# A change to a kernel

A Trainium2 kernel in raw Bass. Each change is traced through the code before it is run; then its result is given, and at the end why.

## The inputs

From the reference program:

~~~python
kernel_name = 'mk_prb_d1_jaxref_r8_18a394'
~~~

The reference program's inputs, by name, type and shape:

~~~text
L0_attn_x: float32 [8, 512, 128]
L0_attn_c_attn_w: float32 [384, 128]
L0_attn_c_attn_b: float32 [384]
L0_attn_q2l_w: float32 [32, 8]
L0_attn_q2l_b: float32 [32]
L0_attn_kv2l_w: float32 [32, 8]
L0_attn_kv2l_b: float32 [32]
L0_attn_l2o_w: float32 [8, 32]
L0_attn_l2o_b: float32 [8]
L0_attn_wqk_w: float32 [32, 32]
L0_attn_wqk_b: float32 [32]
L0_attn_cproj_w: float32 [128, 128]
L0_attn_cproj_b: float32 [128]
L0_ffn_router_w: float32 [7, 128]
L0_ffn_routing_bias: float32 [7]
L0_ffn_sw1: float32 [352, 128]
L0_ffn_sw2: float32 [128, 352]
L0_ffn_sw3: float32 [352, 128]
L0_ffn_ew1: float32 [7, 352, 128]
L0_ffn_ew2: float32 [7, 128, 352]
L0_ffn_ew3: float32 [7, 352, 128]
~~~

## The kernel

This version passes the check below. Parts that the changes do not touch are left out, as marked.

~~~python
import numpy as np
import concourse.bass as bass
from concourse import mybir
from contextlib import ExitStack
F32 = mybir.dt.float32
F32R = mybir.dt.float32r
BF16 = mybir.dt.bfloat16
I32 = mybir.dt.int32
U32 = mybir.dt.uint32
ALU = mybir.AluOpType
ACT = mybir.ActivationFunctionType
AX = mybir.AxisListType
B, T, C = 8, 512, 128
H = 16
HD = C // H
L = 32
I = 352
E = 7
P = 128
N = B * T
NT = N // P
HG = P // L
G_PER_PAIR = H // HG
PAIRS = B // 2
PT = 2 * T
QT = T // P
STEPS = PAIRS * H
GROUPS = STEPS // HG
SLOTS = 5
SBANKS = 3
KROWS = 3 * L
SROWS = KROWS + 2
VW = HD + 1
VB = H + 2
PW = [T - P * j for j in range(QT)]
PCOLS = T + P
IC = [P, P, I - 2 * P]
TC = 512
TT = TC // P
CHUNKS = N // TC
CW = C + 2
YRING = 4
ETILES = NT + E - 1
ETABLE = ETILES + 2
# ... lines 45 to 50 stand in the diff
def columns(**widths):
    at, out = 0, {}
    for name, w in widths.items():
        out[name] = slice(at, at + w)
        at += w
    return out, at
EARLY, EARLY_W = columns(ident=P, wvr=VB * HD)
# ... lines 58 to 60 left out
LATE, LATE_W = columns(cosr=T, sinr=T, mask=T, wqk=P, wqk_b=1, lat_b=4)
def packed(table, width, **parts):
    out = np.zeros((P, width), np.float32)
    for name, where in table.items():
        part = np.asarray(parts[name], np.float32)
# ... lines 66 to 71 left out
def shape_constants():
# ... lines 73 to 82 left out
    return {
# ... lines 84 to 93 left out
        "tileno": np.broadcast_to(np.arange(ETABLE, dtype=np.float32), (P, ETABLE)),
    }
def build(nc, d, out):
    ctx = ExitStack()
    with ctx:
        def keep(name, shape, dt):
# ... lines 100 to 114 stand in the diff
                return attn_stack.enter_context(nc.sbuf_tensor(name, shape, dt))
            late = sb("late", [P, LATE_W], F32)
# ... lines 117 to 126 stand in the diff
        def sb(name, shape, dt):
            return tmp.enter_context(nc.sbuf_tensor(name, shape, dt))
        x = sb("x", [P, XRING, TT, C], F32)
        xn = sb("xn", [P, NT, CW], F32)
# ... lines 131 to 165 left out
        before, cnt, nt_e, end_e, off_e = (sb(name, [P, E], F32) for name in ("before", "cnt", "nt_e", "end_e",
                                                                             "off_e"))
        tot = pr
        tk1, tk2, tq1, tq2 = (dkq[:, kind, 1, :].bitcast(F32) for kind in range(4))
        ident, wvr = early[:, EARLY["ident"]], early[:, EARLY["wvr"]]
# ... lines 171 to 219 left out
        XT, VBK, HB, QB, SY, FB = bank[0:2], bank[2:4], bank[0:4], bank[4:6], bank[6], bank[7]
        X3 = d["x"].rearrange("(t p) c -> p t c", p=P)
        with nc.Block() as block:
            @block.sync
            def _(sp):
                for s, i in enumerate(ORDER):
                    if s >= XRING:
                        sp.wait_ge(xn_ready, TT * (s - XRING + 1))
                        sp.wait_ge(stats_ready, s - XRING + 1)
                    sp.dma_start(x[:, i % XRING, :, :], X3[:, TT * i:TT * (i + 1), :]).then_inc(x_in[i], 16)
                    if s == XRING - 1:
                        sp.dma_start(shared[:], d["shared"]).then_inc(shared_in, 16)
                sp.dma_start(wl2_raw[:], d["wl2"]).then_inc(wl2_in, 16)
                sp.dma_start(late[:], d["late"]).then_inc(late_in, 16)
                def store_base(c):
                    sp.wait_ge(so_added, c + 1)
                    sp.dma_start(out[TC * c:TC * (c + 1), :].rearrange("(t p) c -> p t c", p=P),
                                 x[:, c % XRING, :, :]).then_inc(base_out[c % XRING], 16)
                def reload(c):
                    sp.wait_ge(base_out[c % XRING], 16)
                    sp.dma_start(x[:, c % XRING, :, :], X3[:, TT * c:TT * (c + 1), :]).then_inc(x_again[c % XRING], 16)
                for c in range(CHUNKS):
                    cols = slice(TC * c, TC * (c + 1))
                    sp.wait_ge(qk_high, 2 * c + 2)
                    sp.wait_ge(qk_low, 2 * c + 2)
                    if c == 2:
                        sp.wait_ge(latent_out, 64)
                    for hl, tile in enumerate((qkH, qkL)):
                        sp.dma_start(latent[hl, :, :, cols].rearrange("k c n -> c k n"), tile[:].bitcast(F32)
                                     ).then_inc(latent_out, 16)
                    if c == 2:
                        for G in range(2):
                            for r, hl in enumerate((0, 0, 1)):
                                sp.dma_start(stk[L * r:L * (r + 1), G, :, :].bitcast(F32),
                                             latent[hl, :, L * G:L * (G + 1), 0:PT].rearrange("k i n -> i k n")
                                             ).then_inc(stk_set, 16)
                    if c:
                        store_base(c - 1)
                    if 2 <= c < 2 + XRING:
                        reload(c - 2 + XRING)
                store_base(CHUNKS - 1)
                sp.wait_ge(latent_out, 32 * CHUNKS)
                for i in range(XRING):
                    sp.wait_ge(base_out[i], 32)
                sp.wait_ge(late_in, 16)
                sp.wait_ge(stk_set, 96)
# ... lines 266 to 450 left out
                def split_product(out_, wH, wL, aH, aL):
                    nc.tensor.matmul(out_, wH, aH, start=True, stop=False)
                    nc.tensor.matmul(out_, wH, aL, start=False, stop=False)
                    return nc.tensor.matmul(out_, wL, aH, start=False, stop=True)
# ... lines 455 to 528 left out
            def _(dve):
# ... lines 530 to 702 left out
                def shared_add(c):
# ... lines 704 to 706 left out
                    for t in range(TT * c, TT * (c + 1)):
                        row = x[:, c % XRING, t % TT, :]
                        last = nc.vector.scalar_tensor_tensor(row, SY[:, C * (t % TT):C * (t % TT + 1)],
# ... lines 710 to 713 left out
                for c in range(CHUNKS):
# ... lines 715 to 724 left out
                    shared_gate(c, 2)
                    rope(c, 2)
                    route(c, 3)
# ... lines 728 to 739 stand in the diff
    yT = sb("yT", [C, QT * P], F32)
    xres = sb("xres", [P, 2 * QT, C], F32)
    scratch = sb("scratch", [P, 2, T], BF16)
# ... lines 743 to 748 stand in the diff
    S = bank[0:SBANKS]
    ST = bank[SBANKS:SBANKS + 2]
    Y, PA, M = bank[5], bank[6], bank[7]
    MXT = M[0:2 * QT, 0:P]
    y_clear, ones_set = sem("y_clear"), sem("ones_set")
    stk_in = [sem(f"stk_in{i}") for i in range(2)]
    pa_ready, pa_used = sem("pa_ready"), sem("pa_used")
    k_added, q_added, kh_ready, kl_ready = sem("k_added"), sem("q_added"), sem("kh_ready"), sem("kl_ready")
    wq_ready, qh_ready, qf_ready, ql_ready = sem("wq_ready"), sem("qh_ready"), sem("qf_ready"), sem("ql_ready")
    filled = [sem(f"filled{i}") for i in range(SLOTS)]
    mx_in = [sem(f"mx_in{i}") for i in range(2)]
    s_ready, s_max = sem("s_ready"), sem("s_max")
    mxT_ready, mxT_high, mxT_copied = sem("mxT_ready"), sem("mxT_high"), sem("mxT_copied")
    st_ready, exp_done, cut_done, pv_done = sem("st_ready"), sem("exp_done"), sem("cut_done"), sem("pv_done")
# ... lines 763 to 768 stand in the diff
    def live(G):
        return 1 <= G < GROUPS
    def latent_product(n):
        if n % 2 == 0 and (n + 8) % HG == 0 and live((n + 8) // HG):
            return (n + 8) // HG, 0
        if n % 2 == 0 and (n + 6) % HG == 0 and live((n + 6) // HG):
            return (n + 6) // HG, 1
        return None, None
    def turn_part(n):
        pair, part = (n - 20) // H, (n - 20) % H
# ... lines 779 to 787 left out
    with nc.Block() as block:
        @block.sync
        def _(sp):
            for n in range(FIRST, LAST):
                m = n + 1
                if 0 <= m < STEPS:
                    sp.wait_ge(mxT_copied, m + 1)
                    for hl in range(2):
                        sp.dma_start(KQ[KROWS + hl:KROWS + hl + 1, 1, m % SLOTS, :].bitcast(F32),
                                     mxT[:, m % 2, hl, :].bitcast(F32)).then_inc(mx_in[m % 2], 16)
                m = n + 4
                if 0 <= m < STEPS:
                    g, h, slot = m // HG, m % HG, m % SLOTS
                    if h == 0 and g:
                        sp.wait_ge(kl_ready, 2 * g)
                        sp.wait_ge(qh_ready, 2 * g)
                        sp.wait_ge(ql_ready, 2 * g)
                    if m >= SLOTS:
                        sp.wait_ge(st_ready, 8 * (m - SLOTS) + 8)
                    rows = slice(L * h, L * (h + 1))
# ... lines 808 to 816 stand in the diff
                sp.dma_start(out[rows, :].rearrange("(p t) c -> p t c", t=QT),
                             xres[:, QT * half:QT * (half + 1), :]).then_inc(mixed_out, 16)
        @block.gpsimd
        def _(pool):
            nc.gpsimd.memset(KQ[KROWS:P, 0, :, :].bitcast(F32), -1.0).then_inc(ones_set, 1)
            pool.wait_ge(ones_set, 1)
            def add_k(G, f):
                half = slice(T * f, T * (f + 1))
                pool.wait_ge(pa_used, 8 * (G - 1) + 2 * f + 2)
                nc.gpsimd.tensor_tensor(tk1[:, half], tk1[:, half], tk2[:, half], ALU.add).then_inc(k_added, 1)
            def add_q(G, f):
                half = slice(T * f, T * (f + 1))
                pool.wait_ge(pa_used, 8 * (G - 1) + 4 + 2 * f + 2)
                nc.gpsimd.tensor_tensor(tq1[:, half], tq1[:, half], tq2[:, half], ALU.add).then_inc(q_added, 1)
            def low_k(G, f):
                half = slice(T * f, T * (f + 1))
                pool.wait_ge(kh_ready, 2 * (G - 1) + f + 1)
                nc.gpsimd.tensor_tensor(dkq[:, KL, G % 2, half], tk1[:, half], dkq[:, KH, G % 2, half].bitcast(F32),
                                        ALU.subtract).then_inc(kl_ready, 1)
            def low_q(G, f):
                half = slice(T * f, T * (f + 1))
                pool.wait_ge(qf_ready, 2 * (G - 1) + f + 1)
                nc.gpsimd.tensor_tensor(dkq[:, QL, G % 2, half], tq2[:, half], dkq[:, QH, G % 2, half].bitcast(F32),
# ... lines 840 to 853 stand in the diff
                        step = min(PW[slot], PCOLS - PW[slot])
                        diag = prob[:, n % 4, slot, 0:2 * step].rearrange("p (b k) -> p b k", b=2)[:, :, 0:P]
# ... lines 856 to 862 stand in the diff
                half = slice(T * f, T * (f + 1))
                act.wait_ge(k_added, 2 * (G - 1) + f + 1)
                if G >= 2 and f == 0:
                    for m in range(HG * (G - 2), HG * (G - 1)):
                        act.wait_ge(filled[m % SLOTS], 48 * (m // SLOTS + 1))
                nc.scalar.copy(dkq[:, KH, G % 2, half], tk1[:, half]).then_inc(kh_ready, 1)
            def load_latents(G, r):
                pair, g = G // G_PER_PAIR, G % G_PER_PAIR
                if G >= 3 and r == 0:
                    act.wait_ge(pa_ready, 8 * (G - 2))
# ... lines 873 to 882 stand in the diff
                    act.dma_start(out[PT * pair:PT * (pair + 1), :].rearrange("(f p t) c -> p f (t c)", f=2, t=QT),
                                 xres[:].rearrange("p (f t) c -> p f (t c)", f=2)).then_inc(mixed_out, 16)
                if n % H == 9 and 0 <= n < STEPS:
                    pair = n // H
                    if pair:
                        act.wait_ge(mixed_out, 16 * pair)
# ... lines 889 to 891 left out
                for i in range(8):
# ... lines 893 to 903 left out
                    if i == 0 and 0 <= m < STEPS:
# ... lines 905 to 907 left out
                        nc.scalar.copy(mxT[:, m % 2, 0, :], MXT).then_inc(mxT_high, 1)
                    pair = values_of(n)
                    if i == 7 and n % 2 == 1 and pair is not None:
                        act.wait_ge(pv_done, pair + 1)
                        if pair:
                            act.wait_ge(z_ready, pair)
                        nc.scalar.copy(ysb[:], Y[:]).then_inc(y_copied, 1)
                    pair, f = turn_part(n)
                    if i == 3 and pair is not None:
# ... lines 917 to 923 stand in the diff
                        half = slice(T * wf, T * (wf + 1))
                        act.wait_ge(wq_ready, 2 * (wG - 1) + wf + 1)
                        nc.scalar.activation(dkq[:, QH, wG % 2, half], M[:], ACT.Identity, bias=wqk_b
                                             ).then_inc(qh_ready, 1)
# ... lines 928 to 939 stand in the diff
            def m_free():
                for key, s in (("mx", mxT_copied), ("z", z_used), ("yt", ynT_copied), ("o", o_added),
                               ("wq", qf_ready)):
                    if issued[key]:
                        pe.wait_ge(s, issued[key])
            def value_round(pair, j, first, final):
                batches, head = 2 * pair // H, 2 * pair % H
                if first:
                    if pair:
                        pe.wait_ge(y_copied, pair)
# ... lines 950 to 953 left out
                for b in range(2):
                    cell, at = prob_at(b, j)
                    for hp in range(2):
                        q = 2 * b + hp
                        last = nc.tensor.matmul(Y[L * q:L * q + VW, c0:T],
# ... lines 959 to 961 left out
                if final:
                    last.then_inc(pv_done, 1)
            def project(G, part, ab):
                f = part % 2
                kd = 2 - 2 * (part // 2) + ab
                use = 8 * (G - 1) + 2 * part + ab
                if part == 0 and ab == 0 and G >= 2:
                    pe.wait_ge(stk_in[G % 2], 48 * (G // 2))
                if use:
# ... lines 971 to 978 stand in the diff
                        for b in range(2):
                            q = QT - 1 - key_tile(b, slot)
                            w = max(P * (q + 1), 2 * P)
                            k = 8 * m + 2 * slot + b
                            if slot == 0 and b == 0:
                                pe.wait_ge(filled[m % SLOTS], 48 * (m // SLOTS + 1))
                            if k >= SBANKS:
                                pe.wait_ge(s_max, k - SBANKS + 1)
# ... lines 987 to 1014 left out
                    if slot == 1 and pair is not None:
                        m_free()
                        for t in range(QT):
                            last = nc.tensor.transpose(M[:, P * t:P * (t + 1)], yn[:, pair % 2, QT * f + t, :], ident)
# ... lines 1019 to 1028 left out
                    if slot == 1 and pair is not None:
                        pe.wait_ge(y_copied, pair + 1)
                        m_free()
                        Z = M[:].rearrange("p (b q c) -> p q b c", b=2, q=QT)
                        for q in range(QT):
                            last = nc.tensor.transpose(Z[:, q], ysb[:, P * q:P * (q + 1)], ident)
                        last.then_inc(z_ready, 1)
                        issued["z"] += 1
                    pair, f = out_part(n)
# ... lines 1038 to 1044 stand in the diff
                    pair = values_of(n)
                    if (n % 2, slot) == (0, 1) and pair is not None:
                        value_round(pair, 2, True, False)
                    if (n % 2, slot) == (0, 3) and pair is not None:
                        value_round(pair, 3, False, False)
                    if (n % 2, slot) == (1, 0) and pair is not None:
# ... lines 1051 to 1071 stand in the diff
            def rope(G, part, ab):
                f = part % 2
                half = slice(T * f, T * (f + 1))
                t1, t2 = ((tk1, tk2), (tq1, tq2))[part // 2]
                kd = 2 - 2 * (part // 2) + ab
                if G > 1 and part // 2 == 0 and ab == 0:
                    dve.wait_ge(kl_ready, 2 * (G - 2) + f + 1)
                if G > 1 and part // 2 == 1 and ab == 0:
                    dve.wait_ge(wq_ready, 2 * (G - 2) + f + 1)
                    dve.wait_ge(ql_ready, 2 * (G - 2) + f + 1)
# ... lines 1082 to 1090 stand in the diff
                        q = QT - 1 - key_tile(b, i // 2)
                        w = P * (q + 1)
                        k = 8 * m + i
                        dve.wait_ge(s_ready, k + 1)
                        if k >= 2:
                            dve.wait_ge(s_max, k - 1)
# ... lines 1097 to 1108 left out
                    if i == 7 and pair is not None:
                        dve.wait_ge(out_ready, 2 * pair + f + 1)
                        dve.wait_ge(xres_in, 16 * (pair + 1))
                        rows = xres[:, QT * f:QT * (f + 1), :].rearrange("p t c -> p (t c)")
# ... lines 1113 to 1116 left out
                    if i == 5 and pair is not None:
                        Z = M[:].rearrange("p (t h c) -> p t h c", t=2 * QT, h=2)
# ... lines 1119 to 1121 left out
                        batches, head = 2 * pair // H, 2 * pair % H
                        if head == 0 and batches >= 2:
                            dve.wait_ge(ynT_ready, 2 * (batches - 1))
                        o = yn[:, batches % 2, :, HD * head:HD * (head + 2)].rearrange("p t (h d) -> p t h d", h=2)
# ... lines 1126 to 1309 stand in the diff
    for h in range(n):
        out[h * a:(h + 1) * a, h * b:(h + 1) * b] = w
    return out
def kernel(L0_attn_x, L0_attn_c_attn_w, L0_attn_c_attn_b, L0_attn_q2l_w, L0_attn_q2l_b, L0_attn_kv2l_w,
# ... lines 1314 to 1332 left out
    w13 = np.concatenate([a(L0_ffn_ew1), a(L0_ffn_ew3)], axis=1).transpose(2, 0, 1)
    w2 = np.zeros((E, 3 * P, C), np.float32)
    w2[:, :I] = a(L0_ffn_ew2).transpose(0, 2, 1)
    k = shape_constants()
    arrays = {
# ... lines 1338 to 1350 left out
        "wl2": np.tile(kinds, (3, 1, 1)),
# ... lines 1352 to 1363 left out
~~~

## The check

Each version is built for the chip and then run in the instruction-level simulator with its race detector on. The run must end, and the outputs must be finite and agree with the reference within bounds. A version can fail by a data race, a semaphore race, a deadlock, NaN or inf, wrong values, a read of memory that it has not written, or a refusal by the build. The simulator fills memory that was never written with NaN and refuses most reads of bytes that still belong to an earlier tile.

## Change 1, to the kernel above

~~~diff
--- before.py
+++ after.py
@@ -45,6 +45,8 @@
 MASKED = -3.0e38
 SCALE = float(L) ** -0.5
 FIRST, LAST = -7, STEPS + 4
+XL, XV = 5, 3
+XW = ETABLE // XL
 KH, KL, QH, QL = range(4)
 XRING = 4
 ORDER = list(range(XRING, CHUNKS)) + list(range(XRING))
@@ -100,15 +102,18 @@
             return ctx.enter_context(nc.sbuf_tensor(name, shape, dt))
         def sem(name):
             return ctx.enter_context(nc.semaphore(name))
+        def under(*parts):
+            with ExitStack() as below:
+                return [below.enter_context(nc.sbuf_tensor(*part)) for part in parts]
         bank = [ctx.enter_context(nc.psum_tensor(f"bank{i}", [P, 512], F32)) for i in range(8)]
         latent = nc.dram_tensor("latent", [2, 2, C, N], F32, kind="Internal").ap()
         sorted_x = nc.dram_tensor("sorted_x", [ETABLE * P, CW], F32, kind="Internal").ap()
         early = keep("early", [P, EARLY_W], F32)
         tile_expert = keep("tile_expert", [P, ETABLE], I32)
         const_row = keep("const_row", [P, C], F32)
+        w13, = under(("w13", [C, E, 2 * I], F32))
+        w13L, = under(("w13L", [C, E, 2 * I], F32R))
         dkq = keep("dkq", [P, 4, 2, PT], F32R)
-        w13 = dkq[:].rearrange("p k g n -> p (k g n)")[:, 0:E * 2 * I].bitcast(F32).rearrange("p (e i) -> p e i", e=E)
-        w13_in, mixed_out = sem("w13_in"), sem("mixed_out")
         attn_stack = ExitStack()
         with attn_stack:
             def sb(name, shape, dt):
@@ -117,10 +122,12 @@
             wout = sb("wout", [C, C], F32)
             wl2 = sb("wl2", [KROWS, 4, P], F32R)
             v_all = sb("v_all", [P, NT, VB, VW], F32)
+            w13H, w2 = under(("w13H", [C, E, 2 * I], F32R), ("w2", [P, E, 3, C], F32))
             stk = sb("stk", [KROWS, 2, 2, PT], F32R)
+            turns = [sb(name, [P, PT], F32) for name in ("tk1", "tk2", "tq1", "tq2")]
             prologue(nc, d, bank, sem, early, tile_expert, const_row, wout, wl2, v_all, late, stk, dkq, latent, sorted_x, out)
-            attention(nc, d, bank, sem, sb, early, late, wout, wl2, v_all, stk, dkq, w13, w13_in, mixed_out, latent, out)
-        experts(nc, d, bank, sem, early, w13, w13_in, mixed_out, tile_expert, const_row, sorted_x, out)
+            attention(nc, d, bank, sem, sb, early, late, wout, wl2, v_all, stk, turns, dkq, (w13, w13H, w13L, w2),
+                      latent, tile_expert, const_row, sorted_x, out, under)
 def prologue(nc, d, bank, sem, early, tile_expert, const_row, wout, wl2, v_all, late, stk, dkq, latent, sorted_x, out):
     tmp = ExitStack()
     with tmp:
@@ -728,12 +735,13 @@
                     if c:
                         shared_add(c - 1)
                 shared_add(CHUNKS - 1)
-def attention(nc, d, bank, sem, sb, early, late, wout, wl2, v_all, stk, dkq, w13, w13_in, mixed_out, latent, out):
+def attention(nc, d, bank, sem, sb, early, late, wout, wl2, v_all, stk, turns, dkq, expert_weights, latent, tile_expert,
+              const_row, sorted_x, out, under):
+    _, g1 = under(("before_g1", [P, (SLOTS - 1) * PT], F32), ("g1", [P, 2, I], F32))
+    _, gg = under(("before_gg", [P, (2 * SLOTS - 1) * PT], F32), ("gg", [P, 2, I], F32))
     KQ = sb("KQ", [P, 2, SLOTS, PT], F32R)
-    tk1 = sb("tk1", [P, PT], F32)
-    tk2 = sb("tk2", [P, PT], F32)
-    tq1 = sb("tq1", [P, PT], F32)
-    tq2 = sb("tq2", [P, PT], F32)
+    tk1, tk2, tq1, tq2 = turns
+    w13, w13H, w13L, w2 = expert_weights
     prob = sb("prob", [P, 4, QT, PCOLS], F32)
     ysb = sb("ysb", [P, T], F32)
     yn = sb("yn", [P, 2, 2 * QT, C], F32)
@@ -743,6 +751,16 @@
     mx = sb("mx", [P, 2, 2 * QT], F32)
     mxT = sb("mxT", [2 * QT, 2, 2, P], F32R)
     rz = sb("rz", [P, 2 * QT, 2], F32)
+    xs_late = sb("xs_late", [P, (XL - XV) * XW, CW], F32)
+    xsH = sb("xsH", [C, 2, P], F32R)
+    xsL = sb("xsL", [C, 2, P], F32R)
+    token = sb("token", [P, ETILES], U32)
+    ye = sb("ye", [P, YRING, C], F32)
+    old_v = v_all[:].rearrange("p t b w -> p (t b w)")
+    xs_early = old_v[:, 0:XV * XW * CW].rearrange("p (t c) -> p t c", c=CW)
+    gT = old_v[:, XV * XW * CW:XV * XW * CW + 6 * P].rearrange("p (s k t) -> p s k t", s=2, k=3)
+    def xs(t):
+        return xs_early[:, t] if t < XV * XW else xs_late[:, t - XV * XW]
     ident = early[:, EARLY["ident"]]
     cosr, sinr, mask = late[:, LATE["cosr"]], late[:, LATE["sinr"]], late[:, LATE["mask"]]
     wqk, wqk_b, lat_b = late[:, LATE["wqk"]], late[:, LATE["wqk_b"]], late[:, LATE["lat_b"]]
@@ -763,6 +781,16 @@
     y_copied, z_ready, rz_ready, z_used = sem("y_copied"), sem("z_ready"), sem("rz_ready"), sem("z_used")
     ynT_ready, ynT_copied, out_ready, o_added = sem("ynT_ready"), sem("ynT_copied"), sem("out_ready"), sem("o_added")
     xres_in = sem("xres_in")
+    mixed_out, w13_in, w2_in = sem("mixed_out"), sem("w13_in"), sem("w2_in")
+    xs_in = [sem(f"xs_in{i}") for i in range(XL)]
+    w_high, w_low = sem("w_high"), sem("w_low")
+    xsT_ready, xs_high, xs_low = sem("xsT_ready"), sem("xs_high"), sem("xs_low")
+    h_ready, silu_done, gate_done = sem("h_ready"), sem("silu_done"), sem("gate_done")
+    gT_ready, gT_copied, ye_ready, ye_copied = sem("gT_ready"), sem("gT_copied"), sem("ye_ready"), sem("ye_copied")
+    tokens_ready = sem("tokens_ready")
+    scattered = [sem(f"scattered{i}") for i in range(2)]
+    XT, YE, GT = bank[4], bank[5], bank[6:8]
+    xs_rows = sorted_x.rearrange("(t p) c -> p t c", p=P)
     def chunk(n):
         k = n - FIRST
         return 1 + k // HG, k % HG
@@ -808,9 +836,6 @@
                     for r, parts in enumerate((slice(KH, QH + 1, 2), slice(KH, QL + 1, 3), slice(KL, QH + 1))):
                         sp.dma_start(KQ[L * r:L * (r + 1), :, slot, :].bitcast(F32),
                                      dkq[rows, parts, g % 2, :].bitcast(F32)).then_inc(filled[slot], 16)
-            for m in range(STEPS - HG, STEPS):
-                sp.wait_ge(filled[m % SLOTS], 48 * (m // SLOTS + 1))
-            sp.dma_start(w13, d["w13"]).then_inc(w13_in, 16)
             for half in range(2):
                 sp.wait_ge(o_added, 2 * (PAIRS - 1) + half + 1)
                 rows = slice(PT * (PAIRS - 1) + T * half, PT * (PAIRS - 1) + T * (half + 1))
@@ -840,14 +865,14 @@
                                         ALU.subtract).then_inc(ql_ready, 1)
             WORK = {(0, -1): (add_q, 1, 1), (0, 1): (low_k, 1, 1), (1, 1): (add_k, 0, 0), (1, 2): (low_q, 1, 0),
                     (2, -1): (low_q, 1, 1), (2, 0): (add_k, 0, 1), (3, -1): (add_q, 0, 0), (3, 2): (low_k, 0, 0)}
-            def work(n, slot):
+            def turn(n, slot):
                 G, part = chunk(n)
                 if (part, slot) in WORK:
                     op, back, f = WORK[part, slot]
                     if live(G - back):
                         op(G - back, f)
             for n in range(FIRST, LAST):
-                work(n, -1)
+                turn(n, -1)
                 for slot in range(QT):
                     if 0 <= n < STEPS:
                         pool.wait_ge(exp_done, 8 * n + 2 * slot + 2)
@@ -856,7 +881,17 @@
                         nc.gpsimd.affine_select(out=diag, in_=diag, compare_op=ALU.is_ge, fill=0.0, base=0,
                                                 pattern=[[0, 2], [1, P]], channel_multiplier=-1
                                                 ).then_inc(cut_done, 1)
-                    work(n, slot)
+                    turn(n, slot)
+            pool.wait_ge(mixed_out, 16 * (PAIRS + 1))
+            for t in range(ETILES):
+                pool.wait_ge(tokens_ready, t // XW + 1)
+                pool.wait_ge(ye_copied, t + 1)
+                if t >= 2:
+                    pool.wait_ge(scattered[t % 2], 16 * (t // 2))
+                pool.indirect_dma_start(out, bass.IndirectOffsetOnAxis(token[:, t:t + 1], 0), ye[:, t % YRING, :],
+                                        None, compute_op=ALU.add).then_inc(scattered[t % 2], 16)
+            for i in range(2):
+                pool.wait_ge(scattered[i], 16 * (ETILES // 2))
         @block.scalar
         def _(act):
             def high_k(G, f):
@@ -873,10 +908,44 @@
                 act.dma_start(stk[L * r:L * (r + 1), G % 2, :, :].bitcast(F32),
                              latent[(0, 0, 1)[r], :, L * g:L * (g + 1), PT * pair:PT * (pair + 1)
                                     ].rearrange("k i n -> i k n")).then_inc(stk_in[G % 2], 16)
+            def copy_xT(t):
+                act.wait_ge(xsT_ready, t + 1)
+                if t >= 2:
+                    act.wait_ge(h_ready, t - 1)
+                nc.scalar.copy(xsH[:, t % 2, :], XT[:, P * (t % 2):P * (t % 2 + 1)]).then_inc(xs_high, 1)
+            def silu(t):
+                act.wait_ge(h_ready, t + 1)
+                if t >= 2:
+                    act.wait_ge(gate_done, t - 1)
+                nc.scalar.activation(g1[:, t % 2, :], bank[2 * (t % 2)][:, 0:I], ACT.Silu).then_inc(silu_done, 1)
+            def load_rows(i):
+                if i == 0:
+                    act.wait_ge(pv_done, H // 2 * (PAIRS - 1))
+                act.dma_start((xs_early[:, XW * i:XW * (i + 1)] if i < XV else
+                               xs_late[:, XW * (i - XV):XW * (i + 1 - XV)]), xs_rows[:, XW * i:XW * (i + 1), :]
+                              ).then_inc(xs_in[i], 16)
+            def load_w2():
+                act.wait_ge(pa_ready, 8 * GROUPS - 8)
+                act.wait_ge(kl_ready, 2 * GROUPS - 2)
+                act.wait_ge(wq_ready, 2 * GROUPS - 2)
+                act.wait_ge(ql_ready, 2 * GROUPS - 2)
+                act.dma_start(w2[:], d["w2"]).then_inc(w2_in, 16)
+            def load_w13():
+                for m in range(STEPS - HG, STEPS):
+                    act.wait_ge(filled[m % SLOTS], 48 * (m // SLOTS + 1))
+                act.dma_start(w13[:], d["w13"]).then_inc(w13_in, 16)
             for n in range(FIRST, LAST):
                 G, part = chunk(n)
                 if part < 3 and live(G + 1):
                     load_latents(G + 1, part)
+                if n in (53, 54, 55, 56, 57):
+                    load_rows(n - 53)
+                if n == 58:
+                    load_w2()
+                if n == 61:
+                    load_w13()
+                if n in (STEPS, STEPS + 2):
+                    copy_xT((n - STEPS) // 2)
                 if n % H == 8 and 0 <= n - H < STEPS:
                     pair = n // H - 1
                     act.wait_ge(o_added, 2 * pair + 2)
@@ -917,7 +986,8 @@
                         act.wait_ge(ynT_ready, 2 * pair + f + 1)
                         if 2 * pair + f:
                             act.wait_ge(out_ready, 2 * pair + f)
-                        nc.scalar.copy(yT[:], M[:]).then_inc(ynT_copied, 1)
+                        nc.scalar.copy(yT[:].rearrange("c (t p) -> c t p", t=QT), M[:].rearrange("c (p t) -> c t p", t=QT)
+                                       ).then_inc(ynT_copied, 1)
                     if part == 3 and i in (3, 6) and live(G):
                         high_k(G, (3, 6).index(i))
                     if wG is not None and i == 5:
@@ -928,12 +998,17 @@
                     if wG is not None and i == 6:
                         half = slice(T * wf, T * (wf + 1))
                         nc.scalar.activation(tq2[:, half], M[:], ACT.Identity, bias=wqk_b).then_inc(qf_ready, 1)
-            for half in range(2):
-                act.wait_ge(ynT_ready, 2 * (PAIRS - 1) + half + 1)
-                if half == 0:
-                    act.wait_ge(out_ready, 2 * (PAIRS - 1))
-                    act.wait_ge(kl_ready, 2 * GROUPS - 2)
-                nc.scalar.copy((yT, tk1)[half][:, 0:T], (PA, ST[0])[half][:]).then_inc(ynT_copied, 1)
+            for t in range(ETILES):
+                silu(t)
+                if t + 2 < ETILES:
+                    copy_xT(t + 2)
+                if t == 0:
+                    for half in range(2):
+                        act.wait_ge(ynT_ready, 2 * (PAIRS - 1) + half + 1)
+                        if half == 0:
+                            act.wait_ge(out_ready, 2 * (PAIRS - 1))
+                        nc.scalar.copy((yT, ysb)[half][:].rearrange("c (t p) -> c t p", t=QT),
+                                       bank[2 + half][:].rearrange("c (p t) -> c t p", t=QT)).then_inc(ynT_copied, 1)
         @block.tensor
         def _(pe):
             issued = {"mx": 0, "z": 0, "yt": 0, "o": 0, "wq": 0}
@@ -971,8 +1046,62 @@
                     pe.wait_ge(pa_used, use)
                 nc.tensor.matmul(PA[:], wl2[:, kd, :], stk[:, G % 2, 1 - part // 2, T * f:T * (f + 1)], start=True,
                                  stop=True).then_inc(pa_ready, 1)
+            def split_product(out_, wH, wL, aH, aL):
+                nc.tensor.matmul(out_, wH, aH, start=True, stop=False)
+                nc.tensor.matmul(out_, wH, aL, start=False, stop=False)
+                return nc.tensor.matmul(out_, wL, aH, start=False, stop=True)
+            def x_transpose(t):
+                if t % XW == 0:
+                    pe.wait_ge(xs_in[t // XW], 16)
+                if t == 0:
+                    pe.wait_ge(exp_done, 8 * STEPS)
+                if t >= 1:
+                    pe.wait_ge(xs_low, t)
+                nc.tensor.transpose(XT[:, P * (t % 2):P * (t % 2 + 1)], xs(t)[:, 0:C], ident).then_inc(xsT_ready, 1)
+            def expert_of(t):
+                return pe.value_load(tile_expert[0:1, t:t + 1], min_val=0, max_val=E - 1)
+            e_of = {}
+            def hidden(t):
+                if t == 0:
+                    pe.wait_ge(w_low, E)
+                    e_of[0] = expert_of(0)
+                e = e_of[t]
+                pe.wait_ge(xs_low, t + 1)
+                if t >= 2:
+                    pe.wait_ge(gate_done, t - 1)
+                for half in range(2):
+                    cols = slice(I * half, I * (half + 1))
+                    last = split_product(bank[2 * (t % 2) + half][:, 0:I], xsH[:, t % 2, :], xsL[:, t % 2, :],
+                                         w13H[:, bass.ds(e, 1), cols], w13L[:, bass.ds(e, 1), cols])
+                last.then_inc(h_ready, 1)
+                if t + 1 < ETILES:
+                    e_of[t + 1] = expert_of(t + 1)
+            def gate_transpose(u):
+                pe.wait_ge(gate_done, u + 1)
+                if u >= 2:
+                    pe.wait_ge(gT_copied, u - 1)
+                for k in range(3):
+                    last = nc.tensor.transpose(GT[u % 2][0:IC[k], P * k:P * (k + 1)],
+                                               gg[:, u % 2, P * k:P * k + IC[k]], ident)
+                last.then_inc(gT_ready, 1)
+            def last_product(u):
+                if u == 0:
+                    pe.wait_ge(w2_in, 16)
+                pe.wait_ge(gT_copied, u + 1)
+                if u >= 1:
+                    pe.wait_ge(ye_copied, u)
+                for k in range(3):
+                    last = nc.tensor.matmul(YE[:, P * (u % 2):P * (u % 2 + 1)], gT[0:IC[k], u % 2, k, :],
+                                            w2[0:IC[k], bass.ds(e_of[u], 1), k, :], start=(k == 0),
+                                            stop=(k == 2), skip_group_check=True)
+                last.then_inc(ye_ready, 1)
             for n in range(FIRST, LAST):
                 G, part = chunk(n)
+                if n == STEPS:
+                    x_transpose(0)
+                if n == STEPS + 2:
+                    x_transpose(1)
+                    hidden(0)
                 for slot in range(QT):
                     if 0 <= n + 2 < STEPS:
                         m = n + 2
@@ -1038,7 +1167,7 @@
                     if slot == 3 and pair is not None:
                         m_free()
                         for t in range(QT):
-                            last = nc.tensor.matmul(M[:, C * t:C * (t + 1)], yT[:, t:T:QT], wout[:],
+                            last = nc.tensor.matmul(M[:, C * t:C * (t + 1)], yT[:, P * t:P * (t + 1)], wout[:],
                                                     start=True, stop=True, skip_group_check=True)
                         last.then_inc(out_ready, 1)
                         issued["o"] += 1
@@ -1051,21 +1180,31 @@
                         value_round(pair, 1, False, False)
                     if (n % 2, slot) == (1, 2) and pair is not None:
                         value_round(pair, 0, False, True)
+            x_transpose(2)
             pe.wait_ge(z_used, STEPS // 2)
-            pe.wait_ge(pa_used, 8 * GROUPS - 8)
-            pe.wait_ge(exp_done, 8 * STEPS)
-            pe.wait_ge(s_max, 8 * STEPS)
             for half in range(2):
                 for t in range(QT):
-                    last = nc.tensor.transpose((PA, ST[0])[half][:, P * t:P * (t + 1)],
+                    last = nc.tensor.transpose(bank[2 + half][:, P * t:P * (t + 1)],
                                                yn[:, (PAIRS - 1) % 2, QT * half + t, :], ident)
                 last.then_inc(ynT_ready, 1)
+            gate_transpose(0)
             for half in range(2):
                 pe.wait_ge(ynT_copied, 2 * (PAIRS - 1) + half + 1)
                 for t in range(QT):
-                    last = nc.tensor.matmul(S[half][:, C * t:C * (t + 1)], (yT, tk1)[half][:, t:T:QT],
+                    last = nc.tensor.matmul((Y, M)[half][:, C * t:C * (t + 1)], (yT, ysb)[half][:, P * t:P * (t + 1)],
                                             wout[:], start=True, stop=True, skip_group_check=True)
                 last.then_inc(out_ready, 1)
+            hidden(1)
+            x_transpose(3)
+            pe.wait_ge(o_added, 2 * PAIRS)
+            for t in range(2, ETILES + 2):
+                if t < ETILES:
+                    hidden(t)
+                if t + 2 < ETILES:
+                    x_transpose(t + 2)
+                if t <= ETILES:
+                    gate_transpose(t - 1)
+                last_product(t - 2)
         @block.vector
         def _(dve):
             nc.vector.memset(Y[:], 0.0).then_inc(y_clear, 1)
@@ -1082,9 +1221,29 @@
                 dve.wait_ge(pa_ready, 8 * (G - 1) + 2 * part + ab + 1)
                 nc.vector.scalar_tensor_tensor((t1, t2)[ab][:, half], PA[:], lat_b[:, kd:kd + 1], (cosr, sinr)[ab],
                                                ALU.add, ALU.mult).then_inc(pa_used, 1)
+            def low_xT(t):
+                dve.wait_ge(xs_high, t + 1)
+                if t >= 2:
+                    dve.wait_ge(h_ready, t - 1)
+                nc.vector.tensor_tensor(xsL[:, t % 2, :], XT[:, P * (t % 2):P * (t % 2 + 1)],
+                                        xsH[:, t % 2, :].bitcast(F32), ALU.subtract).then_inc(xs_low, 1)
+            def split_expert(e):
+                if e == 0:
+                    dve.wait_ge(w13_in, 16)
+                    dve.wait_ge(pa_ready, 8 * GROUPS - 8)
+                    dve.wait_ge(kl_ready, 2 * GROUPS - 2)
+                nc.vector.tensor_copy(w13H[:, e, :], w13[:, e, :]).then_inc(w_high, 1)
+                dve.wait_ge(w_high, e + 1)
+                nc.vector.tensor_tensor(w13L[:, e, :], w13[:, e, :], w13H[:, e, :].bitcast(F32), ALU.subtract
+                                        ).then_inc(w_low, 1)
+            SPLIT = {(62, 2): 0, (62, 4): 1, (62, 6): 2, (63, 1): 3, (63, 3): 4, (63, 5): 5, (64, 1): 6}
             for n in range(FIRST, LAST):
                 G, part = chunk(n)
                 for i in range(8):
+                    if (n, i) in SPLIT:
+                        split_expert(SPLIT[n, i])
+                    if n in (STEPS + 1, STEPS + 2) and i == 0:
+                        low_xT(n - STEPS - 1)
                     if 0 <= n + 2 < STEPS:
                         m = n + 2
                         b = i % 2
@@ -1126,184 +1285,41 @@
                         nc.vector.tensor_tensor(o, Z[:, :, :, 0:HD], rz[:].unsqueeze(3).to_broadcast([P, 2 * QT, 2, HD]),
                                                 ALU.mult).then_inc(z_used, 1)
             dve.wait_ge(xres_in, 16 * PAIRS)
-            for half in range(2):
-                dve.wait_ge(out_ready, 2 * (PAIRS - 1) + half + 1)
-                rows = xres[:, QT * half:QT * (half + 1), :].rearrange("p t c -> p (t c)")
-                nc.vector.tensor_tensor(rows, rows, S[half][:], ALU.add).then_inc(o_added, 1)
-def experts(nc, d, bank, sem, early, w13, w13_in, mixed_out, tile_expert, const_row, sorted_x, out):
-    tmp = ExitStack()
-    with tmp:
-        def sb(name, shape, dt):
-            return tmp.enter_context(nc.sbuf_tensor(name, shape, dt))
-        w2 = sb("w2", [P, E, 3, C], F32)
-        xs = sb("xs", [P, ETABLE, CW], F32)
-        token = sb("token", [P, ETILES], U32)
-        w13H = sb("w13H", [C, E, 2 * I], F32R)
-        w13L = sb("w13L", [C, E, 2 * I], F32R)
-        xsH = sb("xsH", [C, 2, P], F32R)
-        xsL = sb("xsL", [C, 2, P], F32R)
-        g1 = sb("g1", [P, 2, I], F32)
-        gg = sb("gg", [P, 2, I], F32)
-        gT = sb("gT", [P, 2, 3, P], F32)
-        ye = sb("ye", [P, YRING, C], F32)
-        ident = early[:, EARLY["ident"]]
-        XL = 5
-        XW = ETABLE // XL
-        xs_in, w2_in = [sem(f"xs_in{i}") for i in range(XL)], sem("w2_in")
-        w_high, w_low = sem("w_high"), [sem("w_low_dve"), sem("w_low_pool")]
-        xsT_ready, xs_high, xs_low = sem("xsT_ready"), sem("xs_high"), sem("xs_low")
-        h_ready, silu_done, gate_done = sem("h_ready"), sem("silu_done"), sem("gate_done")
-        gT_ready, gT_copied, y_ready, y_copied = (sem("gT_ready"), sem("gT_copied"), sem("ye_ready"),
-                                                  sem("ye_copied"))
-        tokens_ready = sem("tokens_ready")
-        scattered = [sem(f"scattered{i}") for i in range(2)]
-        XT, Y, GT = bank[4], bank[5], bank[6:8]
-        ON_POOL = [e for e in range(E) if e % 3 == 2]
-        ON_DVE = [e for e in range(E) if e % 3 != 2]
-        xs_rows = sorted_x.rearrange("(t p) c -> p t c", p=P)
-        with nc.Block() as block:
-            @block.sync
-            def _(sp):
-                for i in range(XL):
-                    sp.dma_start(xs[:, XW * i:XW * (i + 1), :], xs_rows[:, XW * i:XW * (i + 1), :]
-                                 ).then_inc(xs_in[i], 16)
-                    if i == 0:
-                        sp.dma_start(w2[:], d["w2"]).then_inc(w2_in, 16)
-            @block.gpsimd
-            def _(pool):
-                for e in ON_POOL:
-                    pool.wait_ge(w_high, e + 1)
-                    nc.gpsimd.tensor_tensor(w13L[:, e, :], w13[:, e, :], w13H[:, e, :].bitcast(F32), ALU.subtract
-                                            ).then_inc(w_low[1], 1)
-                pool.wait_ge(mixed_out, 16 * (PAIRS + 1))
-                for t in range(ETILES):
-                    pool.wait_ge(tokens_ready, t // XW + 1)
-                    pool.wait_ge(y_copied, t + 1)
+            for t in range(ETILES + 2):
+                if t < ETILES:
+                    dve.wait_ge(silu_done, t + 1)
                     if t >= 2:
-                        pool.wait_ge(scattered[t % 2], 16 * (t // 2))
-                    pool.indirect_dma_start(out, bass.IndirectOffsetOnAxis(token[:, t:t + 1], 0), ye[:, t % YRING, :],
-                                            None, compute_op=ALU.add).then_inc(scattered[t % 2], 16)
-                for i in range(2):
-                    pool.wait_ge(scattered[i], 16 * (ETILES // 2))
-            @block.scalar
-            def _(act):
-                def copy_xT(t):
-                    act.wait_ge(xsT_ready, t + 1)
-                    if t >= 2:
-                        act.wait_ge(h_ready, t - 1)
-                    nc.scalar.copy(xsH[:, t % 2, :], XT[:, P * (t % 2):P * (t % 2 + 1)]).then_inc(xs_high, 1)
-                act.wait_ge(w13_in, 16)
-                for e in range(E):
-                    nc.scalar.copy(w13H[:, e, :], w13[:, e, :]).then_inc(w_high, 1)
-                for t in range(2):
-                    copy_xT(t)
-                for t in range(ETILES):
-                    act.wait_ge(h_ready, t + 1)
-                    if t >= 2:
-                        act.wait_ge(gate_done, t - 1)
-                    nc.scalar.activation(g1[:, t % 2, :], bank[2 * (t % 2)][:, 0:I], ACT.Silu).then_inc(silu_done, 1)
-                    if t + 2 < ETILES:
-                        copy_xT(t + 2)
-            @block.tensor
-            def _(pe):
-                def split_product(out_, wH, wL, aH, aL):
-                    nc.tensor.matmul(out_, wH, aH, start=True, stop=False)
-                    nc.tensor.matmul(out_, wH, aL, start=False, stop=False)
-                    return nc.tensor.matmul(out_, wL, aH, start=False, stop=True)
-                def x_transpose(t):
-                    if t % XW == 0:
-                        pe.wait_ge(xs_in[t // XW], 16)
-                    if t >= 1:
-                        pe.wait_ge(xs_low, t)
-                    nc.tensor.transpose(XT[:, P * (t % 2):P * (t % 2 + 1)], xs[:, t, 0:C], ident
-                                        ).then_inc(xsT_ready, 1)
-                x_transpose(0)
-                x_transpose(1)
-                pe.wait_ge(w_low[0], len(ON_DVE))
-                pe.wait_ge(w_low[1], len(ON_POOL))
-                def expert_of(t):
-                    return pe.value_load(tile_expert[0:1, t:t + 1], min_val=0, max_val=E - 1)
-                e_of = {0: expert_of(0)}
-                for t in range(ETILES + 2):
-                    if t < ETILES:
-                        e = e_of[t]
-                        pe.wait_ge(xs_low, t + 1)
-                        if t >= 2:
-                            pe.wait_ge(gate_done, t - 1)
-                        for half in range(2):
-                            cols = slice(I * half, I * (half + 1))
-                            last = split_product(bank[2 * (t % 2) + half][:, 0:I], xsH[:, t % 2, :], xsL[:, t % 2, :],
-                                                 w13H[:, bass.ds(e, 1), cols], w13L[:, bass.ds(e, 1), cols])
-                        last.then_inc(h_ready, 1)
-                    if t + 1 < ETILES:
-                        e_of[t + 1] = expert_of(t + 1)
-                    if t + 2 < ETILES:
-                        x_transpose(t + 2)
-                    if 1 <= t <= ETILES:
-                        u = t - 1
-                        pe.wait_ge(gate_done, u + 1)
-                        if u >= 2:
-                            pe.wait_ge(gT_copied, u - 1)
-                        for k in range(3):
-                            last = nc.tensor.transpose(GT[u % 2][0:IC[k], P * k:P * (k + 1)],
-                                                       gg[:, u % 2, P * k:P * k + IC[k]], ident)
-                        last.then_inc(gT_ready, 1)
-                    if t >= 2:
-                        u = t - 2
-                        if u == 0:
-                            pe.wait_ge(w2_in, 16)
-                        pe.wait_ge(gT_copied, u + 1)
-                        if u >= 1:
-                            pe.wait_ge(y_copied, u)
-                        for k in range(3):
-                            last = nc.tensor.matmul(Y[:, P * (u % 2):P * (u % 2 + 1)], gT[0:IC[k], u % 2, k, :],
-                                                    w2[0:IC[k], bass.ds(e_of[u], 1), k, :], start=(k == 0),
-                                                    stop=(k == 2), skip_group_check=True)
-                        last.then_inc(y_ready, 1)
-            @block.vector
-            def _(dve):
-                def low_xT(t):
-                    dve.wait_ge(xs_high, t + 1)
-                    if t >= 2:
-                        dve.wait_ge(h_ready, t - 1)
-                    nc.vector.tensor_tensor(xsL[:, t % 2, :], XT[:, P * (t % 2):P * (t % 2 + 1)],
-                                            xsH[:, t % 2, :].bitcast(F32), ALU.subtract).then_inc(xs_low, 1)
-                for e in ON_DVE:
-                    dve.wait_ge(w_high, e + 1)
-                    nc.vector.tensor_tensor(w13L[:, e, :], w13[:, e, :], w13H[:, e, :].bitcast(F32), ALU.subtract
-                                            ).then_inc(w_low[0], 1)
-                low_xT(0)
-                low_xT(1)
-                for t in range(ETILES + 2):
-                    if t < ETILES:
-                        dve.wait_ge(silu_done, t + 1)
-                        if t >= 2:
-                            dve.wait_ge(gT_ready, t - 1)
-                        nc.vector.tensor_tensor(gg[:, t % 2, :], g1[:, t % 2, :], bank[2 * (t % 2) + 1][:, 0:I],
-                                                ALU.mult).then_inc(gate_done, 1)
-                    if t % XW == 0:
-                        last = min(t + XW, ETILES)
-                        dve.wait_ge(xs_in[t // XW], 16)
-                        nc.vector.tensor_copy(token[:, t:last], xs[:, t:last, C + 1]).then_inc(tokens_ready, 1)
-                    if t + 2 < ETILES:
-                        low_xT(t + 2)
-                    if t >= 2:
-                        u = t - 2
-                        dve.wait_ge(y_ready, u + 1)
-                        if u >= YRING:
-                            dve.wait_ge(scattered[u % 2], 16 * ((u - YRING) // 2 + 1))
-                        nc.vector.scalar_tensor_tensor(ye[:, u % YRING, :], Y[:, P * (u % 2):P * (u % 2 + 1)],
-                                                       xs[:, u, C:C + 1], const_row[:], ALU.mult, ALU.add
-                                                       ).then_inc(y_copied, 1)
-                    if 1 <= t <= ETILES:
-                        u = t - 1
-                        dve.wait_ge(gT_ready, u + 1)
-                        if u >= 2:
-                            dve.wait_ge(y_ready, u - 1)
-                        nc.vector.tensor_copy(gT[:, u % 2, 0:2, :].rearrange("p k t -> p (k t)"),
-                                              GT[u % 2][:, 0:2 * P])
-                        nc.vector.tensor_copy(gT[0:IC[2], u % 2, 2, :], GT[u % 2][0:IC[2], 2 * P:3 * P]
-                                              ).then_inc(gT_copied, 1)
+                        dve.wait_ge(gT_ready, t - 1)
+                    nc.vector.tensor_tensor(gg[:, t % 2, :], g1[:, t % 2, :], bank[2 * (t % 2) + 1][:, 0:I], ALU.mult
+                                            ).then_inc(gate_done, 1)
+                if t % XW == 0:
+                    last = min(t + XW, ETILES)
+                    rows = (xs_early[:, t:last] if t < XV * XW else xs_late[:, t - XV * XW:last - XV * XW])
+                    dve.wait_ge(xs_in[t // XW], 16)
+                    nc.vector.tensor_copy(token[:, t:last], rows[:, :, C + 1]).then_inc(tokens_ready, 1)
+                if t + 2 < ETILES:
+                    low_xT(t + 2)
+                if t == 0:
+                    for half in range(2):
+                        dve.wait_ge(out_ready, 2 * (PAIRS - 1) + half + 1)
+                        rows = xres[:, QT * half:QT * (half + 1), :].rearrange("p t c -> p (t c)")
+                        nc.vector.tensor_tensor(rows, rows, (Y, M)[half][:], ALU.add).then_inc(o_added, 1)
+                if t >= 2:
+                    u = t - 2
+                    dve.wait_ge(ye_ready, u + 1)
+                    if u >= YRING:
+                        dve.wait_ge(scattered[u % 2], 16 * ((u - YRING) // 2 + 1))
+                    nc.vector.scalar_tensor_tensor(ye[:, u % YRING, :], YE[:, P * (u % 2):P * (u % 2 + 1)],
+                                                   xs(u)[:, C:C + 1], const_row[:], ALU.mult, ALU.add
+                                                   ).then_inc(ye_copied, 1)
+                if 1 <= t <= ETILES:
+                    u = t - 1
+                    dve.wait_ge(gT_ready, u + 1)
+                    if u >= 2:
+                        dve.wait_ge(ye_ready, u - 1)
+                    nc.vector.tensor_copy(gT[:, u % 2, 0:2, :].rearrange("p k t -> p (k t)"), GT[u % 2][:, 0:2 * P])
+                    nc.vector.tensor_copy(gT[0:IC[2], u % 2, 2, :], GT[u % 2][0:IC[2], 2 * P:3 * P]
+                                          ).then_inc(gT_copied, 1)
 def block_diagonal(w, n):
     a, b = w.shape
     out = np.zeros((n * a, n * b), w.dtype)
~~~

### Trace

1. Hunks in order.
- Constants: XL=5, XV=3, XW=40//5=8 (NT=32, ETILES=38, ETABLE=40).
- `under` allocates tensors and frees them at once. w13 and w13L take bytes that `dkq` then takes; `w13_in` and `mixed_out` move into attention.
- w13H and w2 lie under `stk` and the four `turns`; `experts` is no longer called.
- g1 and gg lie under KQ, behind padding tensors.
- New xs_late, xsH, xsL, token, ye; xs_early and gT are views of v_all.
- New semaphores; XT=bank4, YE=bank5, GT=bank6:8.
- Sync loses the w13 load. Pool: rename, scatter loop.
- ACT: copy_xT, silu, load_rows, load_w2, load_w13; the yT copies are permuted; the tail reads banks 2 and 3.
- PE: expert routines; the tail loses three waits and uses banks 2, 3, Y, M.
- DVE: low_xT, split_expert, expert loop. The `experts` block is removed.

2. Addresses, per partition, assuming that a freed tensor's bytes go to the next allocation. w13, w13L and w13H are 7·704·4 = 19712 B each; w2 is 10752 B; dkq is 32768 B. `w13, = under(...)` and `w13L, = under(...)` are two separate calls, and each frees its tensor before returning, so both begin at dkq's base and cover the same 19712 B. w13H and w2 share one call: w13H covers stk (16384) and 3328 B of tk1; w2 covers bytes 19712 to 30464, the rest of tk1, tk2, tq1 and part of tq2.

3. Does w13L on top of w13 break the split? `tensor_tensor(w13L[:, e, :], w13[:, e, :], w13H...)` is elementwise at the same addresses. It follows `dve.wait_ge(w_high, e + 1)`, so the copy into w13H has finished reading. Nothing reads w13 slice e afterwards. The aliasing is an in-place subtraction.

4. Space: early and late about 8 KB, dkq 32768, v_all 20736, stk with turns 32768, wl2 2048, KQ 40960, prob 40960, ysb/yn/yT/xres/scratch about 18.4 KB, additions 8320+2048+152+2048. The sum is near 211 KB against about 208 KiB = 212992 B. In bytes: early 1088, tile_expert 160, const_row 512, dkq 32768, late 6676, wout 512, wl2 2048, v_all 20736, stk 16384, turns 16384 give 97268; KQ 40960, prob 40960, ysb 2048, yn 8192, yT 2048, xres 4096, scratch 2048, mx 64, mxT 2048, rz 64 give 102528; the additions give 12568. Total 212364, 628 B under the figure in the Trainium skill, "SBUF — State Buffer". Alignment padding is not printed. The prologue now also sits above the turns, 16384 B more; its allocations are left out.

5. load_rows. At n=53, `act.wait_ge(pv_done, 24)`: pv_done counts head pairs, 8 per batch pair, so batches 0 to 5 are consumed. xs_early takes 24·130 = 3120 floats and gT 768, ending at 3888 = 24·18·9, exactly the first 24 tiles. Head pairs 24 to 31 read tiles 24 to 31 if the tile index follows the batch; that operand is left out. xs_late holds tiles 24 to 39. `rows` for t=32 is xs_late[:, 8:14], inside 16.

6. load_w2 at n=58 overwrites the turns. chunk(n) gives G=15 for n=49 to 52, so the last rope, adds and lows lie in n=49 to 56. The waits kl_ready, wq_ready, ql_ready ≥ 30 cover low_k reading tk1, the wq product and low_q reading tq2. high_k precedes low_k through kh_ready; the adds precede those. tk2 is last read by add_k, which precedes high_k. Each reader is behind a wait.

7. load_w13 at n=61 waits for `filled` of steps 60 to 63, the last readers of dkq parity 1. w13 covers kinds KH and KL whole and the start of QH parity 0. Steps 56 to 59 read parity 0: slots 1, 2, 3 reach their final counts through steps 61 to 63, and step 59 (slot 4, 48·12) is awaited by PE before the scores whose s_max, mxT and exp chain ACT has already passed by n=61. low_q reads QH, covered by ql_ready ≥ 30 at n=58. split_expert(0) waits w13_in, pa_ready ≥ 120 and kl_ready ≥ 30, which frees stk and tk1. Sync issues step 63 at n=59, needing st_ready of step 58, so no cycle forms.

8. Bank 4. x_transpose(0) at n=64 waits exp_done ≥ 512; exp of step 63 comes from ACT at n=63 by Pool's count `8 * n + 2 * slot + 2`. copy_xT(0) follows xsT_ready, low_xT(0) follows xs_high, x_transpose(1) waits xs_low ≥ 1. x_transpose(2) waits xs_low ≥ 2, given at DVE n=66. The bank has one user at a time.

9. hidden(0) at n=66 writes banks 0, 1 after w_low ≥ 7; DVE finished its score maxima by n=61, before the last split at (64,1). The removed s_max wait is covered transitively, provided completion of a later DVE instruction implies the earlier reads. Bank 2 follows the same chain; bank 3 follows exp_done ≥ 512.

10. g1 lies at KQ[:, 0, 4], gg at KQ[:, 1, 4], last used by step 59; both writes follow h_ready and so exp_done ≥ 512.

11. Tail banks. gate_transpose(0) writes bank 6 (PA); rope reads ended at G=15, before the splits. The matmul into Y (bank 5) waits ynT_copied ≥ 7 from ACT; y_copied was awaited by the Z transposes. The matmul into M follows z_used ≥ 32. The ACT copy into ysb for half 1 waits ynT_ready ≥ 8, raised by PE transposes issued after the Z transposes that read ysb; matmuls complete in order per the Trainium skill, "TensorE: Matmul & The Clock Gate". hidden(1) rewrites banks 2, 3 after ynT_copied ≥ 8. gate_transpose(1) on bank 7 and last_product(0) on bank 5 follow `pe.wait_ge(o_added, 8)`.

12. Tail order. DVE t=0: gate(0), token copy, low_xT(2), o adds. ACT: silu(0), copy_xT(2), yT copies. PE: x_transpose(2), transposes, gate_transpose(0), products, hidden(1), x_transpose(3) needing xs_low ≥ 3, which DVE gives before the o adds. ACT's silu(0) comes after n=67, and the y copy that PE needs inside its loop is at n=65; no inversion. t=39: gate_transpose is skipped, last_product(37) runs.

13. Layout. The copy gives yT[c, t·128+p] = M[c, p·4+t], so `yT[:, P*t:P*(t+1)]` equals the former `yT[:, t:T:QT]`. The strided PSUM read is fp32 and element-aligned.

14. The barrier before the old block is gone. The scatters wait mixed_out ≥ 80: three ACT stores and two Sync stores. The ACT wait `mixed_out ≥ 16·pair` sits at n=57 at the latest, before the Sync stores. tokens, w2_in and scattered counts are carried over: 19 scatters each, final 304.

15. Weighing. No traced wait is unmet and no overlap is unordered. Remaining risks, by order met: a build refusal on space, with a few hundred bytes spare and an unseen prologue total; then reads under the freed names. The riskiest access is the w13 load over dkq, closed by the `filled` waits and `act.wait_ge(ql_ready, 2 * GROUPS - 2)`. The version is expected to pass.

Verdict before the run: it passes the check (chance of passing: 57 in 100).

### Result

The version passed the check.

## Why change 1 passed

A near version failed with a data race:

~~~text
PsumBankConflict: PSUM bank conflict (core 0): Activation READ(bank4) and the earlier PE WRITE(bank4) both use PSUM bank 4, partitions 0-31, and nothing orders them: the earlier instruction is PE instruction #2279 and engine Activation is only synchronized with PE instructions through #2278.
Prior Instruction I-8793 :  PE Matmult out=[dt.float32@bank4_set+128:[[512, 128], [1, 128]]] in=[dt.float32@early_set:[[272, 128], [1, 128]], dt.float32@v_all_set+130:[[5184, 128], [1, 128]]] start_tensor_calc=True stop_tensor_calc=True is_transpose=True tile_size=(128, 128) tile_position=(0, 0)  update:S[xsT_ready]++1
[cut]
~~~

From that version to this one:

~~~diff
--- before.py
+++ after.py
@@ -945,7 +945,6 @@
                 if n == 61:
                     load_w13()
-                if n == STEPS:
-                    copy_xT(0)
-                    copy_xT(1)
+                if n in (STEPS, STEPS + 2):
+                    copy_xT((n - STEPS) // 2)
                 if n % H == 8 and 0 <= n - H < STEPS:
                     pair = n // H - 1
@@ -1057,6 +1056,6 @@
                 if t == 0:
                     pe.wait_ge(exp_done, 8 * STEPS)
-                if t >= 2:
-                    pe.wait_ge(xs_low, t - 1)
+                if t >= 1:
+                    pe.wait_ge(xs_low, t)
                 nc.tensor.transpose(XT[:, P * (t % 2):P * (t % 2 + 1)], xs(t)[:, 0:C], ident).then_inc(xsT_ready, 1)
             def expert_of(t):
@@ -1101,6 +1100,6 @@
                 if n == STEPS:
                     x_transpose(0)
+                if n == STEPS + 2:
                     x_transpose(1)
-                if n == STEPS + 2:
                     hidden(0)
                 for slot in range(QT):
@@ -1244,6 +1243,6 @@
                     if (n, i) in SPLIT:
                         split_expert(SPLIT[n, i])
-                    if n == STEPS + 1 and i < 2:
-                        low_xT(i)
+                    if n in (STEPS + 1, STEPS + 2) and i == 0:
+                        low_xT(n - STEPS - 1)
                     if 0 <= n + 2 < STEPS:
                         m = n + 2
~~~

The weakest place is bank 4, where `XT` holds two 128-column halves in one bank. The Trainium skill, "PSUM — Partial Sum Buffer", gives the rule: two engines on one bank × quadrant collide even on disjoint columns. The message applies the same rule.

In the near version `x_transpose(0)` and `x_transpose(1)` stood together at `n == STEPS`, and the `xs_low` wait began only at `t >= 2`. I-8793 writes `bank4_set+128` from `v_all_set+130`, which is tile 1 (CW = 130), so it is `x_transpose(1)`. The message is cut before the Activation instruction, but the waits leave only `copy_xT(0)`: `x_transpose(0)` stands behind `exp_done` ≥ 512, `copy_xT(1)` waits for `xsT_ready` ≥ 2, which I-8793 itself raises, and `copy_xT(0)` waits only for `xsT_ready` ≥ 1, raised by the transpose before.

This version has `if t >= 1: pe.wait_ge(xs_low, t)`, as the removed `experts` block did. `low_xT(t-1)` follows `xs_high` ≥ t, so both readers of tile t−1 finish before transpose t writes, and the readers of tile t wait for `xsT_ready` ≥ t+1. The other hunks keep `low_xT(0)` at n = 65 and place `x_transpose(1)`, `copy_xT(1)` and `low_xT(1)` at n = 66, so `low_xT(0)` stands one loop index before the transpose that waits for its count; if the count is late, PE waits. The wait without these moves: not run. On a chip: not run.

The trace in hindsight. Step 8 decided it, with "x_transpose(1) waits xs_low ≥ 1"; step 15 ranked the w13 load as riskiest, whereas the near run failed on bank 4. Step 2 rested on a guess about where freed bytes are reallocated, and steps 3, 6, 7 and 10 built on it. Steps 4, 5, 6, 7, 9 and 11 leaned on left-out lines: prologue allocations, the `v_all` operand, the wq product, the score, exp and rope chains. Step 9 assumed in-order DVE completion. The result settles, for the build and the simulator only, the space margin, the prologue's space and the reads under freed names.

To carry over. When code that alternates two column halves of one PSUM bank is merged into another loop, check that each TensorE write waits for the ScalarE and VectorE reads of the other half, first trips included, and that the awaited increment is issued early enough on its engine.
